# A change to a kernel

A Trainium2 kernel in Tile for eight cores. Each change is traced through the code before it is run; then its result is given, and at the end why.

## The inputs

From the reference program:

~~~python
kernel_name = 'mk_adj_resnorm_d2_adj_256_572df4'
def setup_float32(seed: int = 0):
    np.random.seed(seed)
    _w = jnp.asarray
    def _rec_inputs():
        import jax
        import jax.numpy as jnp
        _gk = jax.random.key(0)
        x = -0.0002928 + 1 * jax.random.normal(jax.random.fold_in(_gk, 1), (16, 1024, 256), jnp.float32)
        _a = jax.random.bernoulli(jax.random.fold_in(_gk, 2), 0.015625, (1024, 1024))
        _a = jnp.logical_or(_a, jnp.swapaxes(_a, -1, -2))
        _a = jnp.logical_or(_a, jnp.eye(1024, dtype=bool))
        _af = _a.astype(jnp.float32)
        _af = _af * jax.random.uniform(jax.random.fold_in(_gk, 3), (1024, 1024), jnp.float32, 0.05, 5.06092)
        adj = _af
        return x, adj
    x, adj = _rec_inputs()
    def _L0_gnn_setup():
        import jax, jax.numpy as jnp
        import numpy as np
        HEADS = 4
        key = jax.random.key(0)
        k1, k2, k3 = jax.random.split(key, 3)
        B, N, C = (16, 1024, 256)
        x = jax.random.normal(k1, (B, N, C), dtype=jnp.float32)
        para = jnp.ones((1, C, 32, 32), dtype=jnp.float32)
        adj = jax.random.normal(k2, (N, N), dtype=jnp.float32)
        kv_w = jax.random.normal(k3, (C, 2 * C), dtype=jnp.float32) * 0.02
        return {'x': x, 'para': para, 'adj': adj, 'kv_w': kv_w}
    _L0_gnn_all = _L0_gnn_setup()
    _L0_gnn_in = {k: v for k, v in _L0_gnn_all.items() if k in ('para', 'kv_w', )}
    del _L0_gnn_all
    def _L1_gnn_setup():
        import jax, jax.numpy as jnp
        import numpy as np
        N = 6890
        B = 32
        IN_DIM = 256
        HID_DIM = 128
        def _make_adj(key):
            a = jax.random.uniform(key, (N, N), dtype=jnp.float32)
            a = (a < 0.001).astype(jnp.float32)
            a = jnp.maximum(a, a.T)
            deg = jnp.sum(a, axis=1, keepdims=True)
            return a / jnp.maximum(deg, 1.0)
        def _graph_conv(x, adj, w_loop, w_neigh, b):
            loop = jnp.einsum('bnd,dh->bnh', x, w_loop)
            neigh = jnp.einsum('nm,bmh->bnh', adj, jnp.einsum('bnd,dh->bnh', x, w_neigh))
            return loop + neigh + b
        key = jax.random.key(0)
        k = jax.random.split(key, 8)
        s1 = 1.0 / np.sqrt(IN_DIM)
        s2 = 1.0 / np.sqrt(HID_DIM)
        return {'x': jax.random.normal(k[0], (B, N, IN_DIM), dtype=jnp.float32), 'adj': _make_adj(k[1]), 'w1_loop': jax.random.normal(k[2], (IN_DIM, HID_DIM), dtype=jnp.float32) * s1, 'w1_neigh': jax.random.normal(k[3], (IN_DIM, HID_DIM), dtype=jnp.float32) * s1, 'b1': jnp.zeros((HID_DIM,), dtype=jnp.float32), 'w2_loop': jax.random.normal(k[4], (HID_DIM, IN_DIM), dtype=jnp.float32) * s2, 'w2_neigh': jax.random.normal(k[5], (HID_DIM, IN_DIM), dtype=jnp.float32) * s2, 'b2': jnp.zeros((IN_DIM,), dtype=jnp.float32)}
    _L1_gnn_all = _L1_gnn_setup()
    _L1_gnn_in = {k: v for k, v in _L1_gnn_all.items() if k in ('w1_loop', 'w1_neigh', 'b1', 'w2_loop', 'w2_neigh', 'b2', )}
    del _L1_gnn_all
    return {
        "x": x,
        "adj": adj,
        "L0_gnn_para": _L0_gnn_in["para"],
        "L0_gnn_kv_w": _L0_gnn_in["kv_w"],
        "L1_gnn_w1_loop": _L1_gnn_in["w1_loop"],
        "L1_gnn_w1_neigh": _L1_gnn_in["w1_neigh"],
        "L1_gnn_b1": _L1_gnn_in["b1"],
        "L1_gnn_w2_loop": _L1_gnn_in["w2_loop"],
        "L1_gnn_w2_neigh": _L1_gnn_in["w2_neigh"],
        "L1_gnn_b2": _L1_gnn_in["b2"],
    }
def setup_inputs():
    return {k: jnp.asarray(v).astype(jnp.bfloat16) for k, v in setup_float32(0).items()}
~~~

## The kernel

This version passes the check below. Parts that the changes do not touch are left out, as marked.

~~~python
import concourse.bass as bass
import concourse.tile as tile
from concourse import mybir
from concourse.libnrt import (
    PhysicalAddress,
    get_dma_mask_from_physical,
    logical_to_physical_core_id,
)
from concourse.masks import make_identity
_N_CORES = 8
F32 = mybir.dt.float32
BF16 = mybir.dt.bfloat16
# ... lines 13 to 15 left out
NB = 2
N = 1024
C = 256
REC_LO = 1e-30
REC_HI = 1e26
def input_shard_spec():
    return {"x": (("core_a", "core_b", "hbm"), None, None)}
class Background:
    def __init__(self):
        self.gens = []
        self.ready = {}
        self.t = 0.0
        self.hold = None
    def push(self, gen, first=False):
        self.gens.insert(0 if first else len(self.gens), gen)
        self.ready[id(gen)] = self.t
    def _advance(self, gen):
        try:
# ... lines 34 to 44 stand in the diff
            gen = self.hold or next((g for g in self.gens if self.ready[id(g)] <= self.t), None)
            if gen is None:
                return
            self._advance(gen)
    def finish(self, gen):
        while gen in self.gens:
            ready = [g for g in self.gens if self.ready[id(g)] <= self.t]
            if self.hold:
                self._advance(self.hold)
            elif gen in ready:
                self._advance(gen)
            elif ready:
                self._advance(ready[0])
            else:
# ... lines 59 to 65 stand in the diff
                self._advance(gen)
def kernel(tc: tile.TileContext, ins: dict, outs: list) -> None:
    nc = tc.nc
    x, adj = ins["x"], ins["adj"]
    out = outs[0]
    kscale = (1.0 + 1e-06) / (8.0 + 1e-06)
    from contextlib import ExitStack
    with ExitStack() as ctx:
        const = ctx.enter_context(tc.sbuf_pool(name="const", bufs=1))
        keep = ctx.enter_context(tc.sbuf_pool(name="keep", bufs=1))
        psum = ctx.enter_context(tc.psum_pool(name="psum", bufs=3))
        ctx.enter_context(tc.manual_schedule(engines={mybir.EngineType.PE}))
        bg = Background()
        pid = nc.sync.partition_id()
        nc.scalar.preload_act_table(ACT.Exp)
        xT = [keep.tile([128, 2, N], BF16, name=f"xT{b}") for b in range(NB)]
        x_nat = [keep.tile([128, 8, C], BF16, name=f"xn{b}") for b in range(NB)]
        adj_n = keep.tile([128, 8, N], BF16, name="adj_n")
        adjT = keep.tile([128, 8, N], BF16, name="adjT")
        para = const.tile([128, 2, N], BF16, name="para")
        kvw = const.tile([128, 2, 2 * C], BF16, name="kvw")
        w1n = const.tile([128, 2, 128], BF16, name="w1n")
        w1l = const.tile([128, 2, 128], BF16, name="w1l")
        w2n = const.tile([128, C], BF16, name="w2n")
        w2l = const.tile([128, C], BF16, name="w2l")
        b1b = const.tile([128, 1], BF16, name="b1b")
        b1 = const.tile([128, 1], F32, name="b1")
        b2p = const.tile([128, C], BF16, name="b2p")
        ones = const.tile([128, 128], BF16, name="ones")
        ident = const.tile([128, 128], BF16, name="ident")
        mhalf = const.tile([128, 8], F32, name="mhalf")
# ... lines 97 to 101 left out
        nc.sync.dma_start(out=x_nat[0][:], in_=x[0].rearrange("(t p) c -> p t c", p=128))
# ... lines 103 to 106 left out
        nc.sync.dma_start(out=x_nat[1][:], in_=x[1].rearrange("(t p) c -> p t c", p=128))
        nc.vector.memset(ones[:], 1.0)
        nc.gpsimd.memset(mhalf[:], -0.5)
        make_identity(nc, ident[:])
        nc.sync.dma_start(out=w1n[:], in_=ins["L1_gnn_w1_neigh"][:, :].rearrange("(k p) m -> p k m", p=128))
# ... lines 112 to 114 left out
        nc.sync.dma_start(out=b1b[:], in_=ins["L1_gnn_b1"][:].unsqueeze(1))
        nc.gpsimd.memset(b2p[:], 0.0)
        nc.sync.dma_start(out=b2p[0:1, :], in_=ins["L1_gnn_b2"][:].unsqueeze(0))
        nc.gpsimd.tensor_copy(out=b1[:], in_=b1b[:])
        nc.sync.dma_start_transpose(out=adjT[:], in_=adj[:, :])
        c_bc = [keep.tile([128, 512 if b == 0 else N], F32, name=f"cbc{b}") for b in range(NB)]
        nbias = [keep.tile([128, 8], F32, name=f"nb{b}") for b in range(NB)]
        kT = [keep.tile([128, 2, N], BF16, name=f"kT{b}") for b in range(NB)]
        qT = [keep.tile([128, 2, N], BF16, name=f"qT{b}") for b in range(NB)]
        vA = [keep.tile([128, 8, 4, 65], BF16, name=f"vA{b}") for b in range(NB)]
        recs = [keep.tile([128, 8, 4], F32, name=f"recs{b}") for b in range(NB)]
# ... lines 126 to 130 left out
        l1 = ctx.enter_context(tc.sbuf_pool(name="l1", bufs=1))
        stage = nc.dram_tensor("stage", [8, NB, N * C], BF16)
        def wtile(shape, dt=F32):
            return psum.tile(shape, dt, tag="w", name="w", bufs=2)
        def stile(shape):
            return psum.tile(shape, F32, tag="s", name="s")
        def evac(eng, out, in_):
            if eng == "a":
                nc.scalar.activation(out=out, in_=in_, func=ACT.Copy)
            else:
                nc.vector.tensor_copy(out=out, in_=in_)
        cps = {}
        def nb_part(b):
            w2 = wtile([128, 8])
            for t in range(8):
                for k in range(2):
                    nc.tensor.matmul(w2[:, t:t + 1], lhsT=xT[b][:, k, t * 128:(t + 1) * 128], rhs=ones[:, 0:1],
                                     start=(k == 0), stop=(k == 1))
            nc.vector.tensor_scalar(out=nbias[b][:], in0=w2[:], scalar1=-1.0 / 512.0, scalar2=None, op0=ALU.mult)
        def c_part(b, h, w):
            for k in range(2):
                nc.tensor.matmul(w, lhsT=ones[:], rhs=xT[b][:, k, h * 512:(h + 1) * 512], start=(k == 0), stop=(k == 1))
# ... lines 153 to 164 left out
        def v_part(b, t, w):
            for k in range(2):
                nc.tensor.matmul(w, lhsT=xT[b][:, k, t * 128:(t + 1) * 128], rhs=kvw[:, k, C:2 * C],
                                 start=(k == 0), stop=(k == 1))
        def v_evac(b, t0, t1_, w, eng):
            evac(eng, vA[b][:, t0:t1_, :, 0:64], w.rearrange("p t (h d) -> p t h d", h=4))
# ... lines 171 to 177 left out
        def vproj(b):
            for g in range(4):
                w = wtile([128, 2, C])
                for j in range(2):
                    v_part(b, g * 2 + j, w[:, j, :])
                v_evac(b, g * 2, g * 2 + 2, w[:], "v")
                yield "pe", 525
        wg = {}
        def wg_unit(b, h, u, sub_eng):
            th = ph.tile([128, 2, 512], F16, name="th", bufs=3)
            if h is None:
                nc.scalar.activation(out=th[:].rearrange("p a m -> p (a m)"), in_=c_bc[b][:], func=ACT.Tanh,
                                     bias=nbias[b][:, u:u + 1], scale=1.0 / 512.0)
                aj = adj_n[:, u, :].rearrange("p (a m) -> p a m", a=2)
            else:
                src = cps[b][:, 0:512] if h == 0 else c_bc[b][:]
                for j in range(2):
                    nc.scalar.activation(out=th[:, j, :], in_=src, func=ACT.Tanh,
                                         bias=nbias[b][:, 2 * u + j:2 * u + j + 1], scale=1.0 / 512.0)
# ... lines 197 to 235 left out
        flags = set()
        def after(f0, f1, gen):
            while f0 not in flags or f1 not in flags:
                yield "gap", 300
            yield from gen
        pre = {}
        Pt = {}
        sched = {"act": 0.0, "done": []}
        def act(ns):
            sched["act"] = max(sched["act"], bg.t) + ns
        def step(b, h, pr, mt):
            s = stile([128, 2, 512])
            for i in range(2):
                nc.tensor.matmul(s[:, i, :], lhsT=kT[b][i * 64:(i + 1) * 64, pr, mt * 128:(mt + 1) * 128],
                                 rhs=qT[b][i * 64:(i + 1) * 64, pr, h * 512:(h + 1) * 512], start=True, stop=True)
            p = pp.tile([128, 2, 512], BF16, name="p")
            nc.scalar.activation(out=p[:], in_=s[:], func=ACT.Exp, scale=float(kscale))
            Pt[b, h, pr, mt] = p
            if len(sched["done"]) >= 3:
                bg.t = max(bg.t, sched["done"][-3])
            bg.t += 263 if mt % 2 == 0 else 480
            sched["act"] = max(sched["act"], bg.t + 150) + 904
            sched["done"].append(sched["act"])
        def pre_tile(b, h):
            if (b, h) not in pre:
                pre[b, h] = l1.tile([128, 4, C], BF16, name="pre", bufs=2)
            return pre[b, h]
        def pv_norm(b, h, pr, i, w, j0, j1):
            rec = recs[b][:, (h * 2 + pr) * 2 + i, j0:j1]
            nc.vector.reciprocal(out=rec, in_=w[:, j0:j1, 64])
            c0 = pr * 128 + i * 64
            nc.vector.tensor_tensor(out=pre_tile(b, h)[:, j0:j1, c0:c0 + 64], in0=w[:, j0:j1, 0:64],
                                    in1=rec.unsqueeze(2).to_broadcast([128, j1 - j0, 64]), op=ALU.mult)
        def pv(b, h, pr):
            yield "gap", 1300
            ps = [Pt.pop((b, h, pr, mt)) for mt in range(8)]
            for i in range(2):
                w = wtile([128, 4, 65])
                for j in range(4):
                    for mt in range(8):
                        nc.tensor.matmul(w[:, j, :], lhsT=ps[mt][:, i, j * 128:(j + 1) * 128],
                                         rhs=vA[b][:, mt, pr * 2 + i, :], start=(mt == 0), stop=(mt == 7))
                    yield "hold", 290
                pv_norm(b, h, pr, i, w, 0, 4)
            flags.add(("pv", b, h, pr))
        def ln_stats(src, j0, j1, eps, mv, rs):
            n = j1 - j0
            st = l1.tile([128, 4, 6], F32, name="st", bufs=4)
            ve = l1.tile([128, 4], F32, name="ve", bufs=4)
            for j in range(n):
                nc.vector.bn_stats(out=st[:, j, :], in_=src[:, j, :])
            for j in range(n):
                nc.vector.bn_aggr(out=mv[:, j0 + j, :], in_=st[:, j, :])
            nc.vector.tensor_scalar(out=ve[:, 0:n], in0=mv[:, j0:j1, 1], scalar1=float(eps), scalar2=None, op0=ALU.add)
            nc.gpsimd.tensor_tensor(out=rs[:, j0:j1], in0=ve[:, 0:n], in1=mhalf[:, 0:n], op=ALU.pow)
        y3 = {}
        t1 = {}
        yT = {}
        hT = {}
        uT = {}
        def l1_tiles(b):
            if b not in yT:
                yT[b] = l1.tile([128, 2, N], BF16, name="yT", bufs=2)
                t1[b] = l1.tile([128, 8, 128], BF16, name="t1", bufs=2)
                hT[b] = l1.tile([128, N], BF16, name="h1T", bufs=2)
# ... lines 301 to 357 stand in the diff
            for mt in range(4):
                nc.tensor.matmul(w, lhsT=t1[b][:, mt, :], rhs=adjT[:, mt, h * 512:(h + 1) * 512],
                                 start=(mt == 0), stop=False)
                yield "hold", 263
            if h == 0:
                for k in range(2):
                    nc.tensor.matmul(w, lhsT=w1l[:, k, :], rhs=yT[b][:, k, 0:512], start=False, stop=False)
                yield "hold", 525
        def h1_b(b, h, w):
            if h == 1:
                for k in range(2):
                    nc.tensor.matmul(w, lhsT=w1l[:, k, :], rhs=yT[b][:, k, 512:1024], start=False, stop=False)
                yield "hold", 525
            for mt in range(4, 8):
                nc.tensor.matmul(w, lhsT=t1[b][:, mt, :], rhs=adjT[:, mt, h * 512:(h + 1) * 512],
                                 start=False, stop=(mt == 7))
                yield "hold", 263
        def h1_relu(b, h, w, eng):
            sl = slice(h * 512, (h + 1) * 512)
            if eng == "a":
                nc.scalar.activation(out=hT[b][:, sl], in_=w, func=ACT.Relu, bias=b1[:, 0:1])
# ... lines 379 to 395 stand in the diff
                yield "hold", 263
            evac(eng, uT[b][:, h * 512:(h + 1) * 512], w[:])
        def l1_mid(b):
            for h in range(2):
                w = wtile([128, 512])
                yield from h1_a(b, h, w[:])
                yield from h1_b(b, h, w[:])
                h1_relu(b, h, w[:], "v")
            yield "gap", 1300
            for h in range(2):
                yield from h1_tr(b, h, "v")
            yield "gap", 1300
            for h in range(2):
                yield from u_part(b, h, "v")
        zt = {}
        def z_pre(b, t, w):
            nc.tensor.matmul(w, lhsT=ones[:], rhs=b2p[:].unsqueeze(1).to_broadcast([128, 2, C]), start=True, stop=False)
            for j in range(2):
                nc.tensor.matmul(w[:, j, :], lhsT=hT[b][:, (t + j) * 128:(t + j + 1) * 128], rhs=w2l[:], start=False, stop=False)
        def l1_back(b, t, w, tail=False):
            for j in range(2):
                nc.tensor.matmul(w[:, j, :], lhsT=uT[b][:, (t + j) * 128:(t + j + 1) * 128], rhs=w2n[:], start=False,
                                 stop=(j == 1))
            r = l1.tile([128, 2, C], F32, name="r", bufs=3)
            nc.vector.scalar_tensor_tensor(out=r[:], in0=w, scalar=0.0, in1=y3[b, t // 4][:, t % 4:t % 4 + 2, :],
                                           op0=ALU.max, op1=ALU.add)
            mv = l1.tile([128, 2, 2], F32, name="mvb", bufs=4)
            rs = l1.tile([128, 2], F32, name="rsb", bufs=4)
            ln_stats(r[:], 0, 2, 4e-5, mv, rs)
            o = l1.tile([128, 2, C], BF16, name="o", bufs=4)
            if tail:
                nm = l1.tile([128, 2], F32, name="nm", bufs=4)
                nc.vector.scalar_tensor_tensor(out=nm[:], in0=mv[:, :, 0], scalar=-1.0, in1=rs[:], op0=ALU.mult, op1=ALU.mult)
            for j in range(2):
                if tail:
                    nc.scalar.activation(out=o[:, j, :], in_=r[:, j, :], func=ACT.Identity, scale=rs[:, j:j + 1],
                                         bias=nm[:, j:j + 1])
                else:
                    nc.vector.tensor_scalar(out=o[:, j, :], in0=r[:, j, :], scalar1=mv[:, j, 0:1], scalar2=rs[:, j:j + 1],
# ... lines 435 to 458 stand in the diff
            v_ = vA[b][:].rearrange("p t a d -> p t (a d)")
            p_ = p[:].rearrange("p t c -> p (t c)")
            with tc.If(val < 128 * 16):
                with tc.For_i(0, 8) as it:
                    j, pr = it // 2, it % 2
                    fq = l1.tile([128, 128], BF16, name="fq", bufs=1)
                    fk = l1.tile([128, N], BF16, name="fk", bufs=1)
                    fv = l1.tile([128, 8, 130], BF16, name="fv", bufs=1)
                    nc.vector.tensor_copy(out=fq[:], in_=q_[:, bass.ds(pr * N + j * 128 + h * 512, 128)])
                    nc.vector.tensor_copy(out=fk[:], in_=k_[:, bass.ds(pr * N, N)])
                    nc.vector.tensor_copy(out=fv[:], in_=v_[:, :, bass.ds(pr * 130, 130)])
                    for i in range(2):
                        s = stile([128, N])
                        for hh in range(2):
                            nc.tensor.matmul(s[:, hh * 512:(hh + 1) * 512],
                                             lhsT=fq[i * 64:(i + 1) * 64, :],
                                             rhs=fk[i * 64:(i + 1) * 64, hh * 512:(hh + 1) * 512],
                                             start=True, stop=True)
                        mx = l1.tile([128, 1], F32, name="fmx", bufs=1)
                        nc.vector.tensor_reduce(out=mx[:], in_=s[:], op=ALU.max, axis=mybir.AxisListType.X)
                        nc.vector.tensor_scalar(out=mx[:], in0=mx[:], scalar1=-float(kscale), scalar2=None, op0=ALU.mult)
                        scr = l1.tile([128, 2 * N], BF16, name="scr", bufs=1)
                        fe, ft = scr[:, 0:N], scr[:, N:2 * N].rearrange("p (t c) -> p t c", t=8)
                        den = l1.tile([128, 1], F32, name="fden", bufs=1)
# ... lines 483 to 493 stand in the diff
                        nc.vector.tensor_scalar(out=p_[:, bass.ds(j * C + pr * 128 + i * 64, 64)], in0=wo[:],
                                                scalar1=den[:, 0:1], scalar2=None, op0=ALU.mult)
                nc.vector.tensor_tensor(out=p[:], in0=p[:], in1=x_nat[b][:, h * 4:(h + 1) * 4, :], op=ALU.add)
                ln_stats(p[:], 0, 4, 1e-5, mv, rs)
        def l1_rest(b):
            yield from l1_mid(b)
            for t in range(0, 8, 2):
                w = wtile([128, 2, C])
                z_pre(b, t, w[:])
                yield "hold", 525
                l1_back(b, t, w[:])
                yield "pe", 263
        cc = ctx.enter_context(tc.collective(replica_groups=[list(range(8))], shared_outs=[stage[:]], sems=8))
        state = {"entered": False, "n": 0}
        def send(b, t0, nt, o):
            sem = cc.sems[state["n"]]
            state["n"] += 1
            lo, hi = t0 * 128, (t0 + nt) * 128
            sv = stage[:, b, lo * C:hi * C]
            ov = out[:, :, :].rearrange("(r b) n c -> b r n c", b=2)[b]
            nc.sync.dma_start(out=ov[0, lo:hi].rearrange("(t p) c -> p t c", p=128), in_=o[:])
            for arm in tc.SwitchCoreId([mybir.EngineType.Pool], n=256):
# ... lines 516 to 523 left out
                    for r in range(1, 8):
                        ps = logical_to_physical_core_id(base + r, par, trn_type="TRN2")
                        total += get_dma_mask_from_physical(ps, root).bit_count()
                    cc.wait_inc(sem, total, acquire=[sv])
                else:
                    pa = PhysicalAddress.from_phys(root, node_id=arm.node_id_4)
                    cc.remote_dma(sv[rank].rearrange("(t p c) -> p t c", p=128, c=C), o[:], remote_sem=sem,
                                  pid=pa.pnc, routing_id=pa.rid,
                                  dma_engine_mask=get_dma_mask_from_physical(arm.pa.phys, root))
            state["entered"] = True
            with tc.If(pid == 0):
                nc.sync.dma_start(out=ov[1:8, lo:hi].rearrange("r (p f) c -> p r (f c)", p=128),
                                  in_=sv[1:8].rearrange("r (p f) -> p r f", p=128))
# ... lines 537 to 556 stand in the diff
            for h in range(2):
                k_part(0, kc, h, wk[kc][:, h * 512:(h + 1) * 512])
        for u in range(4):
            wg_unit(0, 0, u, "v")
# ... lines 561 to 583 stand in the diff
        bg.push(gA)
# ... lines 585 to 591 stand in the diff
            for g in need.get((b, h, pr), []):
                bg.finish(g)
            for mt in range(8):
                step(b, h, pr, mt)
                if mt % 2:
                    bg.fill(max(sched["done"][-2], bg.t + 1500))
            if (b, h, pr) != last:
                bg.push(pv(b, h, pr), first=True)
            if pr == 1 and (b, h) != (1, 1):
# ... lines 601 to 647 stand in the diff
~~~

## The check

Each version is built for the chip and then run in the instruction-level simulator with its race detector on. The run must end, and the outputs must be finite and agree with the reference within bounds. A version can fail by a data race, a semaphore race, a deadlock, NaN or inf, wrong values, a read of memory that it has not written, or a refusal by the build. The simulator fills memory that was never written with NaN and refuses most reads of bytes that still belong to an earlier tile. Tile gives a tile its slot at its first write; tiles of one tag take their slots in the order in which the code first writes them, while other ready work may be reordered; a deadlock over slots is found when the kernel is built.

## Change 1, to the kernel above

~~~diff
--- before.py
+++ after.py
@@ -34,11 +34,15 @@
             kind, ns = next(gen)
         except StopIteration:
             self.gens.remove(gen)
-            self.hold = None
+            if self.hold is gen:
+                self.hold = None
             return
         if kind != "gap":
             self.t += ns
-        self.hold = gen if kind == "hold" else None
+        if kind == "hold":
+            self.hold = gen
+        elif self.hold is gen:
+            self.hold = None
         self.ready[id(gen)] = self.t + (ns if kind == "gap" else 0)
     def fill(self, until):
         while self.t < until:
@@ -59,7 +63,9 @@
                 self.t = min(self.ready[id(g)] for g in self.gens)
     def flush(self):
         while self.gens:
-            gen = self.hold or next((g for g in self.gens if self.ready[id(g)] <= self.t), None)
+            first = self.gens[0]
+            gen = first if self.ready[id(first)] <= self.t else self.hold or next(
+                (g for g in self.gens if self.ready[id(g)] <= self.t), None)
             if gen is None:
                 self.t = min(self.ready[id(g)] for g in self.gens)
             else:
@@ -301,57 +307,49 @@
                 uT[b] = l1.tile([128, N], BF16, name="uT", bufs=2)
                 for h in range(2):
                     y3[b, h] = l1.tile([128, 4, C], BF16, name="y3", bufs=4)
-        def front_stats(b, h, tail):
-            p = pre_tile(b, h)
+        def mv_rs():
             mv = l1.tile([128, 4, 2], F32, name="mva", bufs=4)
             rs = l1.tile([128, 4], F32, name="rsa", bufs=4)
-            step_ = 2 if tail else 4
-            for j0 in range(0, 4, step_):
-                j1 = j0 + step_
-                nc.vector.tensor_tensor(out=p[:, j0:j1, :], in0=p[:, j0:j1, :], in1=x_nat[b][:, h * 4 + j0:h * 4 + j1, :],
-                                      op=ALU.add)
-                ln_stats(p[:, j0:j1, :], j0, j1, 1e-5, mv, rs)
-            return p, mv, rs
-        def l1_front(b, h, tail=False):
+            return mv, rs
+        def y_transpose(b, h, j0, n, y, w):
+            for ct in range(2):
+                for j in range(n):
+                    nc.tensor.transpose(w[:, ct, j * 128:(j + 1) * 128], y[:, j, ct * 128:(ct + 1) * 128], ident[:])
+        def t1_part(b, h, j0, n, w):
+            for j in range(n):
+                t = h * 4 + j0 + j
+                for k in range(2):
+                    nc.tensor.matmul(w[:, j, :], lhsT=yT[b][:, k, t * 128:(t + 1) * 128], rhs=w1n[:, k, :],
+                                     start=(k == 0), stop=(k == 1))
+        def y3_part(b, h, j0, n, y):
+            nc.gpsimd.tensor_scalar(out=y3[b, h][:, j0:j0 + n, :], in0=y, scalar1=3.0, scalar2=0.0, op0=ALU.mult, op1=ALU.add)
+        def l1_front(b, h):
             l1_tiles(b)
-            step_ = 2 if tail else 4
             yield "gap", 1000
             cb = guard_count(b, h)
-            p, mv, rs = front_stats(b, h, tail)
+            p = pre_tile(b, h)
+            mv, rs = mv_rs()
+            nc.vector.tensor_tensor(out=p[:], in0=p[:], in1=x_nat[b][:, h * 4:h * 4 + 4, :], op=ALU.add)
+            ln_stats(p, 0, 4, 1e-5, mv, rs)
             yield "gap", 1000
-            ci = guard_flag(cb)
+            ci = guard_flag(cb, wtile([128, 16])[:])
             yield "gap", 2500
             fallback(b, h, ci, p, mv, rs)
-            ys = {}
-            for j0 in range(0, 4, step_):
-                y = l1.tile([128, step_, C], BF16, name="y%d" % step_, bufs=2 if tail else 1)
-                for j in range(step_):
-                    nc.vector.tensor_scalar(out=y[:, j, :], in0=p[:, j0 + j, :], scalar1=mv[:, j0 + j, 0:1],
-                                            scalar2=rs[:, j0 + j:j0 + j + 1], op0=ALU.subtract, op1=ALU.mult)
-                ys[j0] = y
+            y = l1.tile([128, 4, C], BF16, name="y4", bufs=1)
+            for j in range(4):
+                nc.vector.tensor_scalar(out=y[:, j, :], in0=p[:, j, :], scalar1=mv[:, j, 0:1], scalar2=rs[:, j:j + 1],
+                                        op0=ALU.subtract, op1=ALU.mult)
             yield "gap", 1400
-            for j0 in range(0, 4, step_):
-                j1 = j0 + step_
-                y = ys[j0]
-                w = wtile([128, 2, step_ * 128], BF16)
-                for ct in range(2):
-                    for j in range(step_):
-                        nc.tensor.transpose(w[:, ct, j * 128:(j + 1) * 128], y[:, j, ct * 128:(ct + 1) * 128], ident[:])
-                n0 = (h * 4 + j0) * 128
-                evac("a" if tail else "v", yT[b][:, :, n0:n0 + step_ * 128], w[:])
-                nc.gpsimd.tensor_scalar(out=y3[b, h][:, j0:j1, :], in0=y[:], scalar1=3.0, scalar2=0.0, op0=ALU.mult, op1=ALU.add)
-                yield "pe", 150 * step_
+            w = wtile([128, 2, 512], BF16)
+            y_transpose(b, h, 0, 4, y, w)
+            evac("v", yT[b][:, :, h * 512:(h + 1) * 512], w[:])
+            y3_part(b, h, 0, 4, y[:])
+            yield "pe", 600
             yield "gap", 1000
-            for j0 in range(0, 4, step_):
-                j1 = j0 + step_
-                w = wtile([128, step_, 128])
-                for j in range(step_):
-                    t = h * 4 + j0 + j
-                    for k in range(2):
-                        nc.tensor.matmul(w[:, j, :], lhsT=yT[b][:, k, t * 128:(t + 1) * 128], rhs=w1n[:, k, :],
-                                         start=(k == 0), stop=(k == 1))
-                evac("v", t1[b][:, h * 4 + j0:h * 4 + j1, :], w[:])
-                yield "pe", 150 * step_
+            w = wtile([128, 4, 128])
+            t1_part(b, h, 0, 4, w)
+            evac("v", t1[b][:, h * 4:h * 4 + 4, :], w[:])
+            yield "pe", 600
             flags.add(("front", b, h))
             yield "gap", 1000
         def h1_a(b, h, w):
@@ -379,17 +377,17 @@
             else:
                 nc.vector.tensor_scalar(out=hT[b][:, sl], in0=w, scalar1=b1[:, 0:1], scalar2=0.0, op0=ALU.add, op1=ALU.max)
         hn = {}
-        def h1_tr(b, h, eng):
+        def h1_tr(b, h, eng, wt=None):
             if b not in hn:
                 hn[b] = l1.tile([128, 8, 128], BF16, name="h1n", bufs=2)
-            wt = wtile([128, 4, 128], BF16)
+            wt = wt or wtile([128, 4, 128], BF16)
             for j in range(4):
                 t = h * 4 + j
                 nc.tensor.transpose(wt[:, j, :], hT[b][:, t * 128:(t + 1) * 128], ident[:])
             evac(eng, hn[b][:, h * 4:(h + 1) * 4, :], wt[:])
             yield "pe", 280
-        def u_part(b, h, eng):
-            w = wtile([128, 512])
+        def u_part(b, h, eng, w=None):
+            w = w or wtile([128, 512])
             for mt in range(8):
                 nc.tensor.matmul(w[:], lhsT=hn[b][:, mt, :], rhs=adjT[:, mt, h * 512:(h + 1) * 512],
                                  start=(mt == 0), stop=(mt == 7))
@@ -435,24 +433,22 @@
                                             op0=ALU.subtract, op1=ALU.mult)
             send(b, t, 2, o)
         def guard_count(b, h):
+            cl = l1.tile([128, 16], F32, name="cl", bufs=2)
             ok = l1.tile([128, 16], BF16, name="ok", bufs=2)
-            ok2 = l1.tile([128, 16], BF16, name="ok2", bufs=2)
-            cnt = l1.tile([128, 1], F32, name="cnt", bufs=2)
-            cb = l1.tile([128, 1], BF16, name="cb", bufs=2)
             rv = recs[b][:, h * 4:(h + 1) * 4, :].rearrange("p a c -> p (a c)")
-            nc.vector.tensor_scalar(out=ok[:], in0=rv, scalar1=REC_LO, scalar2=None, op0=ALU.is_ge)
-            nc.vector.scalar_tensor_tensor(out=ok2[:], in0=rv, scalar=REC_HI, in1=ok[:], op0=ALU.is_le, op1=ALU.mult)
-            nc.vector.tensor_reduce(out=cnt[:], in_=ok2[:], op=ALU.add, axis=mybir.AxisListType.X)
-            nc.vector.tensor_copy(out=cb[:], in_=cnt[:])
-            return cb
-        def guard_flag(cb):
-            ci = l1.tile([128, 1], mybir.dt.int32, name="ci", bufs=2)
-            w = wtile([128, 1])
-            nc.tensor.matmul(w[:], lhsT=ones[:], rhs=cb[:], start=True, stop=True)
-            nc.vector.tensor_copy(out=ci[:], in_=w[:])
+            nc.gpsimd.tensor_scalar(out=cl[:], in0=rv, scalar1=REC_LO, scalar2=REC_HI, op0=ALU.max, op1=ALU.min)
+            nc.vector.tensor_tensor(out=ok[:], in0=cl[:], in1=rv, op=ALU.is_equal)
+            return ok
+        def guard_flag(ok, w):
+            cf = l1.tile([1, 1], F32, name="cf", bufs=2)
+            ci = l1.tile([1, 1], mybir.dt.int32, name="ci", bufs=2)
+            nc.tensor.matmul(w, lhsT=ones[:], rhs=ok[:], start=True, stop=True)
+            nc.vector.tensor_reduce(out=cf[:], in_=w[0:1, :], op=ALU.add, axis=mybir.AxisListType.X)
+            nc.vector.tensor_copy(out=ci[:], in_=cf[:])
             return ci
-        def fallback(b, h, ci, p, mv, rs):
+        def fallback(b, h, ci, p, mv, rs, wt_of=None):
             ET = mybir.EngineType
+            wt_of = wt_of or wtile
             val = nc.values_load(ci[0:1, 0:1], engines=[ET.PE, ET.Activation, ET.DVE, ET.Pool, ET.SP])
             q_ = qT[b][:].rearrange("p a n -> p (a n)")
             k_ = kT[b][:].rearrange("p a n -> p (a n)")
@@ -483,11 +479,11 @@
                         nc.scalar.activation(out=fe, in_=s[:], func=ACT.Exp, scale=float(kscale), bias=mx[:, 0:1],
                                              accum_out=den[:])
                         nc.vector.reciprocal(out=den[:], in_=den[:])
-                        wt = wtile([128, 8, 128], BF16)
+                        wt = wt_of([128, 8, 128], BF16)
                         for mt in range(8):
                             nc.tensor.transpose(wt[:, mt, :], fe[:, mt * 128:(mt + 1) * 128], ident[:])
                         nc.vector.tensor_copy(out=ft, in_=wt[:])
-                        wo = wtile([128, 64])
+                        wo = wt_of([128, 64], F32)
                         for mt in range(8):
                             nc.tensor.matmul(wo[:], lhsT=ft[:, mt, :], rhs=fv[:, mt, i * 65:i * 65 + 64],
                                              start=(mt == 0), stop=(mt == 7))
@@ -537,20 +533,20 @@
         def drain(g):
             for _ in g:
                 pass
-        junk = const.tile([128, 512], BF16, name="junk")
-        nc.vector.memset(junk[:], 1.0)
         wm = stile([128, N])
         def warm(n):
             for _ in range(n):
-                nc.tensor.matmul(wm[:, 0:256], lhsT=junk[:, 0:128], rhs=junk[:, 0:256], start=True, stop=True)
-        warm(15)
-        wc = stile([128, N])
+                nc.tensor.matmul(wm[:, 0:256], lhsT=ones[:], rhs=ones[:].unsqueeze(1).to_broadcast([128, 2, 128]),
+                                 start=True, stop=True)
+        warm(17)
+        nb_part(0)
+        wc = stile([128, 512])
         cps[0] = wc
-        c_part(0, 0, wc[:, 0:512])
-        nb_part(0)
-        c_part(0, 1, wc[:, 512:1024])
-        warm(4)
-        nc.vector.tensor_copy(out=c_bc[0][:], in_=wc[:, 512:1024])
+        c_part(0, 0, wc[:])
+        wc1 = wtile([128, 512])
+        c_part(0, 1, wc1[:])
+        nc.vector.tensor_copy(out=c_bc[0][:], in_=wc1[:])
+        warm(2)
         wk = [None, None]
         for kc in range(2):
             wk[kc] = stile([128, N])
@@ -561,23 +557,21 @@
         for kc in range(2):
             evac("a", kT[0][:, kc, :], wk[kc][:])
         wgs = [wtile([128, 512]) for _ in range(2)]
-        wv = [None, None]
-        for u in range(4):
-            for t in (2 * u, 2 * u + 1):
-                for ct in range(2):
-                    nc.tensor.matmul(wgs[ct][:], lhsT=x_nat[0][:, t, ct * 128:(ct + 1) * 128], rhs=wg[0, 0, t],
-                                     start=(t == 0), stop=(t == 7))
-            if u == 3:
-                break
-            if u >= 1:
-                wv[u - 1] = stile([128, 4, C])
-                for j in range(4):
-                    v_part(0, (u - 1) * 4 + j, wv[u - 1][:, j, :])
+        for t in range(8):
+            if t == 0:
+                nc.tensor.matmul(wgs[0][:, 0:256], lhsT=ones[:], rhs=ones[:].unsqueeze(1).to_broadcast([128, 2, 128]),
+                                 start=True, stop=True)
+                for _ in range(5):
+                    nc.tensor.matmul(wgs[0][:, 0:256], lhsT=ones[:],
+                                     rhs=ones[:].unsqueeze(1).to_broadcast([128, 2, 128]), start=True, stop=True)
+            for ct in range(2):
+                nc.tensor.matmul(wgs[ct][:], lhsT=x_nat[0][:, t, ct * 128:(ct + 1) * 128], rhs=wg[0, 0, t],
+                                 start=(t == 0), stop=(t == 7))
         for ct in range(2):
             g_evac(0, 0, ct, wgs[ct][:])
-        for g in range(2):
-            v_evac(0, g * 4, g * 4 + 4, wv[g][:], "a")
         gA = chain(wg_units(0, 1, "v"), gpart(0, 1))
+        gV = vproj(0)
+        bg.push(gV)
         gB = chain(cstats(1), wg_units(1, None, "p"), gpart(1, 0))
         gB2 = chain(kproj(1), vproj(1))
         gC = after(("g", 1, 0), ("g", 1, 0), gpart(1, 1))
@@ -585,7 +579,7 @@
         bg.push(gB)
         bg.push(gB2)
         bg.push(gC)
-        need = {(0, 1, 0): [gA], (1, 0, 0): [gB, gB2], (1, 1, 0): [gC]}
+        need = {(0, 0, 1): [gV], (0, 1, 0): [gA], (1, 0, 0): [gB, gB2], (1, 1, 0): [gC]}
         order = [(b, h, pr) for b in range(NB) for h in range(2) for pr in range(2)]
         last = order[-1]
         for (b, h, pr) in order:
@@ -601,47 +595,99 @@
                 bg.push(after(("pv", b, h, 0), ("pv", b, h, 1), l1_front(b, h)), first=True)
             if (b, h, pr) == (0, 1, 1):
                 bg.push(after(("front", 0, 0), ("front", 0, 1), l1_rest(0)))
-        def last_pv():
+        def stileb(shape):
+            return psum.tile(shape, BF16, tag="s", name="s")
+        def free(gen):
+            for kind, ns in gen:
+                yield ("pe" if kind == "hold" else kind), ns
+        def tail():
             b, h, pr = last
-            yield "gap", 700
+            l1_tiles(b)
+            p = pre_tile(b, h)
+            xh = x_nat[b][:, h * 4:h * 4 + 4, :]
+            mv, rs = mv_rs()
+            st = l1.tile([128, 4, 2, 6], F32, name="stt", bufs=1)
+            while ("pv", 1, 1, 0) not in flags:
+                yield "gap", 100
+            nc.vector.tensor_tensor(out=p[:, :, 0:128], in0=p[:, :, 0:128], in1=xh[:, :, 0:128], op=ALU.add)
+            for j in range(4):
+                nc.vector.bn_stats(out=st[:, j, 0, :], in_=p[:, j, 0:128])
             ps = [Pt.pop((b, h, pr, mt)) for mt in range(8)]
             wl = stile([128, 2, 512])
             wl = [wl[:, i, 0:260].rearrange("p (t d) -> p t d", d=65) for i in range(2)]
             for mt in range(8):
+                yield "gap", max(0, sched["done"][mt - 8] + 200 - bg.t)
                 for i in range(2):
                     for j in range(4):
                         nc.tensor.matmul(wl[i][:, j, :], lhsT=ps[mt][:, i, j * 128:(j + 1) * 128],
                                          rhs=vA[b][:, mt, pr * 2 + i, :], start=(mt == 0 and j == 0),
                                          stop=(mt == 7 and j == 3))
                 yield "pe", 290
+            rec = recs[b][:, (h * 2 + pr) * 2:(h * 2 + pr) * 2 + 2, :]
+            for i in range(2):
+                nc.vector.reciprocal(out=rec[:, i, :], in_=wl[i][:, :, 64])
+            ok = guard_count(b, h)
             for j0 in (0, 2):
-                for i in range(2):
-                    pv_norm(b, h, pr, i, wl[i], j0, j0 + 2)
-            flags.add(("pv", b, h, pr))
-        def tail():
+                for j in (j0, j0 + 1):
+                    for i in range(2):
+                        sl = slice(pr * 128 + i * 64, pr * 128 + i * 64 + 64)
+                        nc.vector.scalar_tensor_tensor(out=p[:, j, sl], in0=wl[i][:, j, 0:64], scalar=rec[:, i, j:j + 1],
+                                                       in1=xh[:, j, sl], op0=ALU.mult, op1=ALU.add)
+                    nc.vector.bn_stats(out=st[:, j, 1, :], in_=p[:, j, 128:256])
+                    nc.vector.bn_aggr(out=mv[:, j, :], in_=st[:, j].rearrange("p a c -> p (a c)"))
+                ve = l1.tile([128, 4], F32, name="ve", bufs=4)
+                nc.vector.tensor_scalar(out=ve[:, 0:2], in0=mv[:, j0:j0 + 2, 1], scalar1=1e-5, scalar2=None, op0=ALU.add)
+                nc.gpsimd.tensor_tensor(out=rs[:, j0:j0 + 2], in0=ve[:, 0:2], in1=mhalf[:, 0:2], op=ALU.pow)
             wh = stile([128, N])
-            for h in range(2):
-                yield from h1_a(1, h, wh[:, h * 512:(h + 1) * 512])
-            while ("front", 1, 1) not in flags:
-                yield "gap", 200
-            yield "gap", 600
-            for h in range(2):
-                yield from h1_b(1, h, wh[:, h * 512:(h + 1) * 512])
-                h1_relu(1, h, wh[:, h * 512:(h + 1) * 512], "va"[h])
-            yield "gap", 400
-            for h in range(2):
-                yield from h1_tr(1, h, "va"[h])
-            yield "gap", 600
-            zs = [stile([128, 4, C]) for _ in range(2)]
-            for h in range(2):
-                yield from u_part(1, h, "a")
-                for t in range(h * 4, h * 4 + 4, 2):
-                    z_pre(1, t, zs[t // 4][:, t % 4:t % 4 + 2, :])
+            while ("front", 1, 0) not in flags:
+                yield "gap", 100
+            yield from free(h1_a(1, 0, wh[:, 0:512]))
+            ci = guard_flag(ok, stile([128, 16])[:])
+            yield from free(h1_a(1, 1, wh[:, 512:1024]))
+            yield "gap", 1500
+            fallback(b, h, ci, p, mv, rs, lambda shape, dt: psum.tile(shape, dt, tag="s", name="s"))
+            y = l1.tile([128, 4, C], BF16, name="y4", bufs=1)
+            nm = l1.tile([128, 4], F32, name="nm4", bufs=1)
+            nc.vector.scalar_tensor_tensor(out=nm[:], in0=mv[:, :, 0], scalar=-1.0, in1=rs[:], op0=ALU.mult, op1=ALU.mult)
+            for j in (0, 2, 1, 3):
+                if j < 2:
+                    nc.vector.tensor_scalar(out=y[:, j, :], in0=p[:, j, :], scalar1=mv[:, j, 0:1], scalar2=rs[:, j:j + 1],
+                                            op0=ALU.subtract, op1=ALU.mult)
+                else:
+                    nc.scalar.activation(out=y[:, j, :], in_=p[:, j, :], func=ACT.Identity, scale=rs[:, j:j + 1],
+                                         bias=nm[:, j:j + 1])
+            yield "gap", 900
+            for j0 in (0, 2):
+                w = stileb([128, 2, 256])
+                y_transpose(b, h, j0, 2, y[:, j0:j0 + 2, :], w)
+                n0 = (h * 4 + j0) * 128
+                evac("va"[j0 // 2], yT[b][:, :, n0:n0 + 256], w[:])
+                yield "pe", 270
+            y3_part(b, h, 0, 4, y[:])
+            yield "gap", 300
+            for j0 in (0, 2):
+                w = stile([128, 2, 128])
+                t1_part(b, h, j0, 2, w)
+                evac("va"[j0 // 2], t1[b][:, h * 4 + j0:h * 4 + j0 + 2, :], w[:])
+                yield "pe", 270
+            yield "gap", 300
+            for hh in range(2):
+                sl = wh[:, hh * 512:(hh + 1) * 512]
+                yield from free(h1_b(1, hh, sl))
+                h1_relu(1, hh, sl, "va"[hh])
+            for hh in range(2):
+                if hh == 0:
+                    yield "gap", 100
+                yield from h1_tr(1, hh, "va"[hh], stileb([128, 4, 128]))
+                yield "gap", 300
+            zs = [None, None]
+            for hh in range(2):
+                yield from free(u_part(1, hh, "av"[hh], stile([128, 512])))
+                zs[hh] = stile([128, 4, C])
+                for t in range(hh * 4, hh * 4 + 4, 2):
+                    z_pre(1, t, zs[hh][:, t % 4:t % 4 + 2, :])
+                for t in range(hh * 4, hh * 4 + 4, 2):
+                    l1_back(1, t, zs[hh][:, t % 4:t % 4 + 2, :], tail=True)
                 yield "pe", 1050
-            for t in range(0, 8, 2):
-                l1_back(1, t, zs[t // 4][:, t % 4:t % 4 + 2, :], tail=True)
-                yield "pe", 263
-        bg.push(after(("front", 1, 0), ("front", 1, 0), tail()), first=True)
-        bg.push(after(("pv", 1, 1, 0), ("pv", 1, 1, 1), l1_front(1, 1, tail=True)), first=True)
-        bg.push(last_pv(), first=True)
+        bg.push(tail(), first=True)
         bg.flush()
~~~

### Trace

1. The hunks in order.
 - `_advance`: `hold` is cleared only by its owner.
 - `flush`: `gens[0]`, when ready, runs ahead of a holder.
 - Front: helpers are split out, y tag "y4" has bufs=1, and the `tail` arguments are gone.
 - `h1_tr`, `u_part`: an optional PSUM tile is passed in.
 - Guard: `cl`, `ok`, then a [128,16] matmul, `cf` [1,1] and `ci` [1,1].
 - `fallback`: `wt_of` chooses the PSUM tag.
 - Prologue: `junk` is dropped, `warm` reads `ones`, `wc` is [128,512], `wc1` is a "w" tile, six dummy matmuls write `wgs[0]`, and V for batch 0 goes to the background as `gV`.
 - `need`: gains (0,0,1).
 - `last_pv`, the last front and the old tail become one `tail()`, all on tag "s".

2. PSUM space. Tag "s" is at most [128,1024] fp32, 4 KiB or 2 banks, times 3, so 6 banks. Tag "w" is at most 2 KiB, 1 bank, times 2. That totals 8. The new shapes ([128,16], [128,2,256] BF16, [128,2,128], [128,8,128] BF16) all fit their slots, and the total stays at 8.

3. Prologue slots, with PE in program order.
 - Tag "s": `wm` is 1, `wc` is 2, `wk[0]` is 3, `wk[1]` is 4. `wk[1]` needs a free slot. The last access of `wm` is `warm(2)`, which stands before the `wk` loop, so there is no cycle.
 - Step 0 then needs another slot. `wc` is read by the tanh calls of `wg_unit(0, 0, u, "v")`, already emitted, and the `wk` tiles are evacuated by `evac("a", kT...)`.
 - Tag "w": `w2` of `nb_part(0)`, `wc1`, then `wgs[0]` and `wgs[1]`. The first two are read by DVE (`nbias`, `c_bc`), and neither read depends on the `wgs` matmuls.

4. Do the six dummy writes into `wgs[0][:, 0:256]` pollute g? The t=0 matmul has `start=(t == 0)` over all 512 columns. By the Trainium skill's page on PSUM, `first_mm` clears the bank's bits and overwrites. Matmuls also complete in program order. The value is clean.

5. Operand form: the output is [128,256] and the rhs is `ones[:].unsqueeze(1).to_broadcast([128, 2, 128])`, 256 elements. The broadcast itself resembles `z_pre`, but there the output is 3-D too. Whether the builder wants equal ranks is not printed. The element counts agree, the output is under one bank, and a zero step is expressible. This remains a small refusal risk.

6. Constants: `c_bc[0]` is 512 wide and filled from `wc1`, columns 512 to 1023. `cps[0][:, 0:512]` is all of the new `wc`. The h=0 and h=1 sources are therefore right.

7. Is `vA[0]` written before `pv(0,0,0)` reads it? `pv` is pushed first after the eight steps of (0,0,0). It is not advanced there, because the next loop head runs `bg.finish(gV)`. In `finish`, a holder is drained, otherwise `gen in ready` picks `gV`, whose yields are "pe" and keep it ready. Its four trips write t=0..7. Only then do the steps of (0,0,1) call `fill`. The order holds. The lines that fill column 64 of `vA` are left out and untouched.

8. Guard numbers. `cl` = min(max(rv, 1e-30), 1e26), and a value in range is unchanged, so `is_equal` gives 1. The matmul with ones gives 128 in each of 16 columns. The reduce over `w[0:1, :]` gives 2048, exact in fp32, and the test is `val < 128 * 16`: false for a healthy run. GpSimd touches only `recs` and `cl` in SBUF. The PSUM matmul result is read by DVE. `ci[0:1, 0:1]` is fully written.

9. `flush` preemption. Suppose `l1_rest(0)` holds with a "w" tile open, for example after `h1_a`. `tail` is `gens[0]` and may cut in. Does it claim a "w" slot? Its PSUM tiles are `wl`, `wh`, `stile([128, 16])`, `stileb`, `stile([128, 2, 128])`, `stileb([128, 4, 128])`, `stile([128, 512])`, `zs`, and in the fallback `s` and the lambda's tiles with `tag="s"`. None is "w". `free` turns "hold" into "pe", so `tail` never sets `hold`. The modified `_advance` leaves the other holder in place, and that holder is picked whenever `tail` is not ready. The fronts still obey the hold. After `tail` ends, only `l1_rest(0)` and perhaps a front's closing gap remain, and neither opens a second "w" tile against the other.

10. "s" slots in `tail`. `wl` takes one after old exp tiles release. Its DVE readers (reciprocal, `scalar_tensor_tensor`) depend only on finished matmuls. `wh` takes the second and stays live until `h1_relu`. The flag tile takes the third. In the fallback, `s`, `wt` and `wo` rotate over two slots: `s` is released after the exp, before `wo` is first written. Strict rotation would collide with `wh`, but slots come from a free pool. Next come the two `stileb` and two t1 tiles, each evacuated on DVE or ACT without waiting for later PE work. After relu, h1_tr, u and `zs` each see at least one free slot. No cycle appears.

11. Open accumulation in `wh`: the halves are separate 2 KiB banks, each with its own `start=(mt == 0)`. Transposes between them go to other tiles and so to other banks, and the bits survive. `h1_b` for h=1 adds w1l over `yT` 512:1024, which `tail` wrote with n0=512 and 768. t1 slots 4..7 come from `t1_part(b, h, j0, 2, w)`, whose t is 4,5 and then 6,7.

12. `wl` group: start only at mt=0, j=0, per i, in separate banks. For j=1..3 the bits are clear, so those matmuls overwrite. The columns are disjoint (65 each) and the last stop is mt=7, j=3. The gap index `done[mt - 8]` covers -8..-1, and the list has 64 entries.

13. Normalisation. `rec` is recs rows 6 and 7. `rec[:, i, j:j + 1]` is fp32 [128,1], in0 is the only PSUM tensor, and sl is 128..191 or 192..255. Columns 0..127 had x added after the flag ("pv",1,1,0). Each half has bn_stats over 128 elements, and bn_aggr reads 12 values, two equal chunks: the combined mean and variance over 256. All four rows of `mv` and `rs` are written by j0=0 and j0=2 before `nm`. `st` is fully written.

14. "y4" with bufs=1: does tail's y wait on a later PE transpose? `tail` passes `("front", 1, 0)` before writing y, and that front's transposes and y3 read are already emitted. Each batch-0 front starts at least two eight-step passes from the next, against about 7 µs of gaps. `mva` and `rsa` have 4 slots for four fronts. `ok` and `cl` have two, at most (1,0) and (1,1) live.

15. Output part. `z_pre` per t covers one bank of `zs` with start=True, and `l1_back` follows with start=False. u for hh=0 gives uT columns 0..511, used by t=0 and 2; both `h1_tr` precede u, so all `hn` slots are written. Sends: four from `l1_rest(0)` and four from `tail` use `cc.sems` 0..7 once each, in the same order on every core. The lines inside `send` that enter the collective are left out. The ("front",1,1) flag is no longer set and no one waits for it.

16. Remaining names: `wt or wtile(...)` relies on a tile being truthy, which a plain object is. SBUF loses `junk` and two y2 buffers and gains under 1 KiB.

17. Weighing: no race, lost value or cycle is found. The riskiest access is tail's PSUM use while another generator holds a "w" tile, closed by `tag="s"` on every tail tile and by `if self.hold is gen`. Left over are builder checks on the 2-D output with 3-D rhs and on the 12-wide `bn_aggr`, plus slot handling around the live `wh`. The forecast is a pass.

Verdict before the run: it passes the check (chance of passing: 77 in 100).

### Result

The version deadlocked.

~~~text
concourse.bass_interp.DeadlockException: Deadlock detected!
Tile s_1997 (needed by I-1978, BassTileConditionalBlock from kernel.py::457) is waiting for a slot of tag 's' (without tag= or offset=, a tile's tag is its name) of pool 'psum' (bufs=3); only 1 of that tag's slots is held (by s_1793), but this control-flow block can't start until as many are free as its body uses.
If the tiles on a line above must be live at the same time, raise bufs= for their tag or give some of them another tag.
Core 0, ins I-2072, InstTensorScalarPtr from kernel.py::651 deadlocked waiting for instruction I-2065, InstBNStatsAggregate from kernel.py::294 to complete in instruction I-2072
Core 0, ins I-2072, InstTensorScalarPtr from kernel.py::651 deadlocked waiting for instruction I-2066, InstBNStatsAggregate from kernel.py::294 to complete in instruction I-2072
Core 0, ins I-2072, InstTensorScalarPtr from kernel.py::651 deadlocked waiting for instruction I-2069, InstTensorTensor from kernel.py::296 to complete in instruction I-2072
Core 0, ins I-2073, InstTensorScalarPtr from kernel.py::654 deadlocked waiting for instruction I-2069, InstTensorTensor from kernel.py::296 to complete in instruction I-2073
Core 0, ins I-2073, InstTensorScalarPtr from kernel.py::654 deadlocked waiting for instruction I-2026, InstTensorScalarPtr from kernel.py::490 to complete in instruction I-2073
Core 0, ins I-2073, InstTensorScalarPtr from kernel.py::654 deadlocked waiting for instruction I-2056, InstTensorScalarPtr from kernel.py::490 to complete in instruction I-2073
Core 0, ins I-2073, InstTensorScalarPtr from kernel.py::654 deadlocked waiting for instruction I-2064, InstBNStatsAggregate from kernel.py::294 to complete in instruction I-2073
Core 0, 
~~~

## Trying a fix

The message says the block at line 457, the If in `fallback`, cannot start: `s_1997` wants tag "s" (bufs=3), and one slot is held, by `s_1793`. That holder is `wh`: `tail` starts it in `h1_a` before `fallback` and finishes it in `h1_b` after. The lambda with `tag="s"` puts `s`, `wt` and `wo` all on "s", so the body asks for all three slots before starting, not for two in rotation. The waits at lines 651 and 654 on lines 294, 296 and 490 follow; the list is cut. A repair has to leave the body at most two "s" slots while `wh` is live. Default `wtile` does that, with two `s` tiles, but needs both "w" slots free, so no preempted holder may have one open. Keeping `wh` early preserves the overlap.

~~~diff
--- before.py
+++ after.py
@@ -646,5 +646,7 @@
             yield from free(h1_a(1, 1, wh[:, 512:1024]))
             yield "gap", 1500
-            fallback(b, h, ci, p, mv, rs, lambda shape, dt: psum.tile(shape, dt, tag="s", name="s"))
+            while bg.hold:
+                yield "gap", 100
+            fallback(b, h, ci, p, mv, rs)
             y = l1.tile([128, 4, C], BF16, name="y4", bufs=1)
             nm = l1.tile([128, 4], F32, name="nm4", bufs=1)
~~~

With `wh` live, two "s" slots remain for the body's two `s` tiles, and `wt` and `wo` share "w" as in the other fronts. The loop lets `flush` advance a holder until its "w" tile is finished; `l1_rest(0)` clears its hold at a gap or a "pe" yield, so the loop ends. Tag sizes keep PSUM at 8 banks. The remaining risk is a slot shortage or value fault later in `tail` that the deadlock hid. Chance of passing: 80 in 100.

The patched version passed the check.

The run confirms that the block can start once `wt` and `wo` draw on tag "w" again with `wh` live; the patched version was not run on a chip. The patch cures the fault for the check and keeps `h1_a` early. It gives up the tail's independence of "w": at `fallback`, `tail` now waits for any holder. No run tested whether `while bg.hold` is needed.

## Why change 1 failed

The deciding rule is the message's: the control-flow block "can't start until as many are free as its body uses", whether or not the branch would be taken. Before the change `wt` and `wo` came from `wtile`, so the body drew only `s` from tag "s" and could start beside a live `wh`. `flush` also ran a holder first, so no half-finished "w" tile stood open at a `fallback`.

On a chip. The build stops while the instructions are being ordered, so no program exists and nothing reaches a chip.

The trace in hindsight. Step 10 went wrong. It says "In the fallback, `s`, `wt` and `wo` rotate over two slots: `s` is released after the exp, before `wo` is first written", and adds that slots come from a free pool. That treats tiles inside `tc.If` like straight-line tiles that may take a slot when one falls free. It was assumed, not checked, that the block can start with fewer free slots than its body uses. The step's "No cycle appears" and step 17's finding that there is no cycle fall with it.

The printed code gave the count: three allocations of tag "s" per trip of `i`, six over the two unrolled trips, which can take all of `bufs=3`, and `wh` live from `h1_a` until `h1_relu`. Three plus one exceeds three. The message bears this out: with one slot held, the two free ones were not enough, although `s` is dead before `wo` is written.

Step 9 praised `tag="s"` for keeping `tail` off "w", and step 17 named it as part of what closes the riskiest access. It does keep `tail` off a held "w" slot, but in the fallback it also starves the block. The patched version keeps the first property there by waiting on `bg.hold`. Step 17's list of leftovers mentions "slot handling around the live `wh`" without pursuing it.

To carry over. When a change alters the tags that a `tc.If` body draws on, or the tiles that stay live across it, add for each tag the slots the body uses to those held across the block by tiles that the body does not use, and compare the sum with `bufs`. The block starts only when as many slots of a tag are free as the tiles first written in its body use.
